# A change to a kernel

A Trainium2 kernel in raw Bass. Each change is traced through the code before it is run; then its result is given, and at the end why.

## The inputs

The reference program's inputs, by name, type and shape:

~~~text
x: float32 [32, 128, 128]
cond_1024: float32 [32, 128]
ctx_1024: float32 [32, 77, 128]
L0_xcond_W_mod: float32 [128, 768]
L0_xcond_b_mod: float32 [768]
L0_xcond_W_qkv: float32 [128, 384]
L0_xcond_b_qkv: float32 [384]
L0_xcond_W_proj: float32 [128, 128]
L0_xcond_b_proj: float32 [128]
L0_xcond_W_qc: float32 [128, 128]
L0_xcond_b_qc: float32 [128]
L0_xcond_W_kvc: float32 [128, 256]
L0_xcond_b_kvc: float32 [256]
L0_xcond_W_cproj: float32 [128, 128]
L0_xcond_b_cproj: float32 [128]
L0_xcond_W_mlp1: float32 [128, 512]
L0_xcond_b_mlp1: float32 [512]
L0_xcond_W_mlp2: float32 [512, 128]
L0_xcond_b_mlp2: float32 [128]
~~~

## The kernel

This version passes the check below. Parts that the changes do not touch are left out, as marked.

~~~python
from contextlib import ExitStack
import concourse.bass as bass
from concourse import mybir
B, T, C = 32, 128, 128
H, D = 16, 8
S = 77
F = 512
G = 2
NPAIR = B // G
GT, GS = G * T, G * S
NF = F // 128
MG = 4
NGRP = B // MG
# ... lines 14 to 19 stand in the diff
HALF = 64
KROWS = 62
ROWSTEP = 8
NM = H // 2
# ... lines 24 to 39 left out
MISC = [("max_c1", "back3", 0), ("proj_c", "back4", 1),
# ... lines 41 to 52 left out
        self.par = k % 2
# ... lines 54 to 56 left out
    def first(self, m=1):
        return isinstance(self.n, int) and self.n < m
# ... lines 59 to 72 left out
    def last(self, n=0):
# ... lines 74 to 77 left out
        at = next(n for n, (name, _, unit) in enumerate(uses) if (name, unit) == (stream, u))
# ... lines 79 to 89 left out
        slot, at = self, names.index(name)
# ... lines 91 to 99 left out
LOOP = (2, (NPAIR - 2) // 2)
def slots(engine, emit, between=None):
# ... lines 102 to 110 left out
def block_kernel(nc, x, cond, ctx, w_mod, b_mod, w_qkv, b_qkv, w_proj, b_proj, w_qc, b_qc, w_kvc, b_kvc,
# ... lines 112 to 115 left out
    with es:
        def sb(name, shape, dt=f32):
            return es.enter_context(nc.sbuf_tensor(name, shape, dt))
        def pairbuf(name, shape, dt=f32):
            return [sb(f"{name}{i}", shape, dt) for i in range(2)]
        sems = {}
# ... lines 122 to 124 left out
        xs = sb("xs", [T, B, C])
        ctx_sb = sb("ctx_sb", [S, B, C])
        cond_sb = sb("cond_sb", [B, C])
        wmod_sb = sb("wmod_sb", [C, 6 * C])
        wqkv_sb = sb("wqkv_sb", [C, 3 * C])
        wproj_sb = sb("wproj_sb", [C, C])
        wqc_sb = sb("wqc_sb", [C, C])
        wkvc_sb = sb("wkvc_sb", [C, 2 * C])
        wcproj_sb = sb("wcproj_sb", [C, C])
        w1_sb = sb("w1_sb", [C, F])
        w2_sb = sb("w2_sb", [128, NF, C])
        wdh = sb("wdh", [C, 4, C])
        bmod_sb = sb("bmod_sb", [C, 6])
        bdh = sb("bdh", [C, 4])
        bv_sb = sb("bv_sb", [C, 2])
        bo_sb = sb("bo_sb", [C, 3])
        b1_sb = sb("b1_sb", [128, NF])
        bo2 = sb("bo2", [C, 2])
        ident = sb("ident", [128, 128])
        ident16 = sb("ident16", [128, 128], bf16)
        condT = sb("condT", [C, B])
# ... lines 146 to 152 stand in the diff
        qk_st = pairbuf("qk_st", [128, NM, 2, GT], bf16)
        qkc_st = pairbuf("qkc_st", [128, NM, 2, GT], bf16)
        v_m = pairbuf("v_m", [T, G, H, 32])
        vc_m = pairbuf("vc_m", [T, G, H, 32])
        ln = {}
        for kind, rows in (("x", T), ("ctx", S), ("x1", T)):
# ... lines 159 to 165 left out
        qkcp = sb("qkcp", [C, 2, 3, GT], bf16)
# ... lines 167 to 180 left out
        for kind in ("s", "c"):
            att[kind] = dict(sum=sb(f"{kind}_sum", [128, G, 2, T]),
                             rden=sb(f"{kind}_rden", [T, 2 * G, 8]),
                             o=sb(f"{kind}_o", [T, 2 * G, 8, D]))
# ... lines 185 to 195 stand in the diff
        m_ve = sb("m_ve", [T, MG])
# ... lines 197 to 203 left out
        wide = [es.enter_context(nc.psum_tensor(f"wide{i}", [128, 2, 512], f32)) for i in range(2)]
        ps_max, ps_st = wide
        ps_o = es.enter_context(nc.psum_tensor("ps_o", [128, 512], f32))
# ... lines 207 to 220 stand in the diff
                     "m_stats_set m_mv_set m_ve_set m_rstd_set m_n_set m_nt_ps m_nT_set m_h_ps m_hT_set m_y_ps "
# ... lines 222 to 228 left out
        def w(eng, name, value):
            eng.wait_ge(sems[name], value)
# ... lines 231 to 244 left out
        def batches(p):
            return bass.ds(2 * p.n, G) if not isinstance(p.n, int) else slice(2 * p.n, 2 * p.n + G)
# ... lines 247 to 251 left out
        u32 = mybir.dt.uint32
        block = es.enter_context(nc.Block())
        @block.sync
        def _(sp):
            def o_rows(src):
                return src.rearrange("(j r m) c -> r j m c", r=2, m=2 * D)
            def halves(n, src, at, name):
                for s_ in range(2):
# ... lines 260 to 291 stand in the diff
                        sp.dma_start(dst[c:128:ROWSTEP], parts[:].rearrange("c a p t -> c (a p) t")[:, a:b + 4:b + 3 - a]
# ... lines 293 to 297 left out
            def slot(s):
# ... lines 299 to 330 left out
                if a:
                    w(sp, "qk1_set", a.n + 1)
                    stack(qk_st[a.par], qkp, f"qk_in{a.par}", 1)
                    w(sp, "qk2_set", a.n + 1)
                    stack(qk_st[a.par], qkp, f"qk_in{a.par}", 2)
                if f:
# ... lines 337 to 348 stand in the diff
                    sp.dma_start(w1_sb[:], w_mlp1).then_inc(sems["w12_in"], 16)
                    sp.dma_start(w2_sb[:], w_mlp2.rearrange("(k f) c -> f k c", k=NF)).then_inc(sems["w12_in"], 16)
            slots(sp, slot, between)
            def store(g, par):
                w(sp, "m_out_set", g + 1)
                src = m_out[par][:]
                at = bass.ds(g, 1) if not isinstance(g, int) else slice(g, g + 1)
                dst = out.rearrange("(g b) t c -> g t b c", b=MG)[at].rearrange("o t b c -> t (o b) c")
                sp.dma_start(dst, src).then_inc(sems[f"out{par}"], 16)
# ... lines 358 to 363 left out
        def _(pool):
            nc.gpsimd.memset(ident[:], 0.0).then_inc(sems["z_pool"], 1)
            pool.wait_ge(sems["z_pool"], 1)
            nc.gpsimd.affine_select(out=ident[:], in_=ident[:], compare_op=ALU.not_equal, fill=1.0, base=0,
                                    pattern=[[-1, 128]], channel_multiplier=1).then_inc(sems["z_pool"], 1)
            pool.wait_ge(sems["z_pool"], 2)
            nc.gpsimd.tensor_copy(ident16[:], ident[:]).then_inc(sems["id_set"], 1)
# ... lines 371 to 376 stand in the diff
                nc.gpsimd.tensor_tensor(L["ve"][:], L["mv"][:, :, 1], eps_sb[0:L["rows"], 0:G],
                                        ALU.add).then_inc(sems[f"{kind}_ve_set"], 1)
# ... lines 379 to 383 left out
            def halves(p, rest, dst, name):
                nc.gpsimd.tensor_copy(dst[1], rest).then_inc(sems[f"{name}1_set"], 1)
                w(pool, f"{name}1_set", p.n + 1)
                nc.gpsimd.tensor_tensor(dst[2], rest, dst[1], ALU.subtract).then_inc(sems[f"{name}2_set"], 1)
            def parts(p, whole, dst, rest, ready, name, loaded):
# ... lines 389 to 395 left out
                w(pool, f"{name}h_set", p.n + 1)
# ... lines 397 to 409 stand in the diff
                hold(pool, counted, NU * p.n + 2 * b + 2)
                nc.gpsimd.tensor_copy(nmt[:, b, 0], mxt[:, b]).then_inc(sems[high], 1)
                w(pool, high, 2 * p.n + b + 1)
                nc.gpsimd.tensor_tensor(nmt[:, b, 1], mxt[:, b], nmt[:, b, 0], ALU.subtract).then_inc(sems[both], 1)
            def m_rstd_step(g):
                w(pool, "m_mv_set", g + 1)
                nc.gpsimd.tensor_tensor(m_ve[:], m_mv[:, :, 1], eps_sb[:, 0:MG], ALU.add).then_inc(sems["m_ve_set"], 1)
                w(pool, "m_ve_set", g + 1)
# ... lines 418 to 435 stand in the diff
                    parts(f, qcx[:], [qkcp[:, 0, n] for n in range(3)], qcr[:], "qc0_set", "qc", "qkc_in")
                if s.last(2):
                    m_rstd_step(0)
# ... lines 439 to 447 stand in the diff
                    split_max(h, 1, mx, nm, "mx_set", "nmh_set", "nm_set", "mts_ps")
                if a:
                    if not a.first():
                        q = a.shift(-1)
# ... lines 452 to 463 stand in the diff
                    rstd("x", far)
                if d:
                    parts(d, kcx[:].rearrange("c (b k) -> c b k", b=G), key_parts,
# ... lines 467 to 496 stand in the diff
        @block.vector
# ... lines 498 to 535 stand in the diff
                    last = nc.vector.bn_stats(L["stats"][:, b], src(b))
# ... lines 537 to 543 left out
            def normalise(kind, p, src, taken):
# ... lines 545 to 548 left out
                for b in range(G):
# ... lines 550 to 560 stand in the diff
            def ctx_of(p):
                return lambda b: ctx_sb[:, batch(p, b)].rearrange("t o c -> t (o c)")
            def maxima(p, u, ready, mxt, keys, done, split):
# ... lines 564 to 568 left out
                nc.vector.reduce_max(mxt[:, b].rearrange("q (x r) -> q r x", r=2)[:, r], src, AX.X,
                                     negate=True).then_inc(sems[done], 1)
            def attention_out(p, kind, job, ready, rden_name, name, taken):
                src = ps_misc[BANK[job]][:].rearrange("q (r m x) -> q r m x", r=2 * G, x=2 * D)
                w(dve, ready, p.n + 1)
                nc.vector.reciprocal(att[kind]["rden"][:], src[:, :, :, D]).then_inc(sems[rden_name], 1)
# ... lines 575 to 577 left out
                nc.vector.tensor_tensor(att[kind]["o"][:], src[:, :, :, 0:D],
                                        att[kind]["rden"][:].unsqueeze(3).to_broadcast([T, 2 * G, 8, D]),
                                        ALU.mult).then_inc(sems[name], 1)
            def rest(psum, bias, part, dst):
                return nc.vector.scalar_tensor_tensor(dst, psum, bias, part, ALU.add, ALU.subtract)
            def residual(p, ready, job, name):
                w(dve, ready, p.n + 1)
# ... lines 585 to 600 stand in the diff
                at = bass.ds(MG * g + b, 1) if not isinstance(g, int) else slice(MG * g + b, MG * g + b + 1)
                return xs[:, at].rearrange("t o c -> t (o c)")
# ... lines 603 to 619 left out
            def m_residual(g, par, first=False):
# ... lines 621 to 623 left out
                nc.vector.tensor_tensor(m_out[par][:], xs[:, group(g)],
                                        ps_yt[:, :].rearrange("t (b c) -> t b c", b=MG), ALU.add).then_inc(sems["m_out_set"], 1)
            def slot(s):
                far, a, h, d, f, e, z = (s.pair(n) for n in ("far", "ahead", "here", "back1", "back2", "back3", "back4"))
                for t in range(BEATS):
                    if t == 3 and s.last(2):
                        dve.wait_ge(sems["x2_set"], NPAIR - 3)
# ... lines 631 to 634 left out
                        residual(z, "projc_ps", "proj_c", "x2_set")
# ... lines 636 to 642 stand in the diff
                        aggregate("x1", d)
# ... lines 644 to 653 left out
                    if t == 4 and a:
# ... lines 655 to 657 left out
                        rest(ps_misc[BANK["qk"]][:, 0:GT], bdh[:, 0:1], qkp[:, 0, 0], qkr[:, 0])
                        rest(ps_misc[BANK["qk"]][:, GT:2 * GT], bdh[:, 1:2], qkp[:, 1, 0],
                             qkr[:, 1]).then_inc(sems["qkr_set"], 1)
# ... lines 661 to 685 stand in the diff
            m_residual(0, 0, True)
# ... lines 687 to 693 left out
            m_residual(NGRP - 2, 0)
# ... lines 695 to 702 stand in the diff
                    w(act, pv, NU * p.n + u - 1)
                nc.scalar.activation(dst[u % 2][:].rearrange("k x q -> k (x q)"), ps_st[:].rearrange("k s x -> k (s x)"),
# ... lines 705 to 736 left out
                    act.wait_ge(sems["b1_in"], 16)
# ... lines 738 to 741 left out
            def m_gate(g, par, first=False):
                w(act, "m_y_ps", g + 1)
                for b in range(MG):
                    last = nc.scalar.activation(m_y[par][:, b * T:(b + 1) * T], ps_y[:, b * T:(b + 1) * T], ACT.Identity,
                                                bias=one(gb_m, g, b), scale=one(mod[:, 5], g, b))
                last.then_inc(sems["m_y_set"], 1)
            def spread(n, src):
                w(act, "gbc_ps", n + 1)
                nc.scalar.activation(gate_bc[:, 4 * n:4 * n + 4].rearrange("p b c -> p (b c)"), src,
                                     ACT.Copy).then_inc(sems["gbc_set"], 1)
            def slot(s):
                a, h, d, f, e, z = (s.pair(n) for n in ("ahead", "here", "back1", "back2", "back3", "back4"))
                for t in range(BEATS):
                    if t == 6 and s.last(2):
                        m_modulate(0, 0, True)
                    if t == 3 and s.last(1):
# ... lines 758 to 767 stand in the diff
                        w(act, "qc_ps", f.n + 1)
                        if f.first():
                            act.wait_ge(sems["bc_in"], 16 * 4)
                        else:
                            w(act, "qcr_set", f.n)
                        nc.scalar.activation(qcx[:], ps_misc[BANK["q_c"]][:, 0:GT], ACT.Identity,
                                             bias=bdh[:, 2:3]).then_inc(sems["qc0_set"], 1)
# ... lines 775 to 781 left out
                            act.wait_ge(sems["mod_set"], 1)
# ... lines 783 to 798 left out
                            act.wait_ge(sems["bd_in"], 16 * 4)
# ... lines 800 to 811 left out
                            act.wait_ge(sems["zvc_set"], 1)
                            act.wait_ge(sems["bc_in"], 16 * 4)
# ... lines 814 to 819 left out
                    if t == 7 and d:
                        w(act, "x1t_ps", d.n + 1)
                        nc.scalar.activation(x1T[:], ps_misc[BANK["x1_t"]][:, 0:GT], ACT.Copy).then_inc(sems["x1T_set"], 1)
# ... lines 823 to 828 left out
                    if use:
# ... lines 830 to 835 stand in the diff
                            act.wait_ge(sems["zv_set"], 1)
                        if not a.first(2):
                            w(act, "pv_ps", NU * (a.n - 1))
                        values(v_m[a.par], T, ps_misc[BANK["v"]][:, 0:G * C]).then_inc(sems["v_set"], 1)
# ... lines 840 to 862 left out
        def _(pe):
            mm, tr = nc.tensor.matmul, nc.tensor.transpose
            pe.wait_ge(sems["id_set"], 1)
            pe.wait_ge(sems["wm_in"], 16 * 2)
            tr(ps_max[:, 0, 0:B], cond_sb[:], ident[0:B, 0:B]).then_inc(sems["cond_t"], 1)
# ... lines 868 to 874 stand in the diff
                    job, p = before
# ... lines 876 to 878 left out
            def scores(p, u, st, keys, counted):
                b, r = divmod(u, 2)
                for j in range(4):
                    for s_ in range(2):
                        lo, m = HALF * s_, 2 * j + r
# ... lines 884 to 887 left out
            def scores_t(p, u, st, counted):
                b, r = divmod(u, 2)
                for j in range(4):
                    for s_ in range(2):
                        lo, m = HALF * s_, 2 * j + r
# ... lines 893 to 896 left out
            def values(p, u, probs, vt, counted):
                b, r = divmod(u, 2)
                at = u * T
                for s_ in range(2):
                    for j in range(4):
                        last = mm(ps_o[32 * j:32 * j + 32, at:at + T], vt[p.par][:, b, 4 * j + 2 * r + s_],
# ... lines 903 to 915 stand in the diff
# ... lines 916 to 929 left out
                    pe.wait_ge(sems["w12_in"], 16 * 2)
# ... lines 931 to 949 left out
            def slot(s):
# ... lines 951 to 979 left out
                for t in range(BEATS):
# ... lines 981 to 988 left out
                    if use:
# ... lines 990 to 993 left out
                        scores(p, u, qkc_st, S, "smaxc_ps")
                    use = s.unit(self_exp(t))
                    if use:
# ... lines 997 to 1003 stand in the diff
# ... lines 1004 to 1033 left out
                    if s.last(1):
                        if t in (0, 1):
                            pe.wait_ge(sems["mxc_set"], NU * NPAIR)
# ... lines 1037 to 1039 left out
                        if t in (5, 6):
                            pe.wait_ge(sems["expc_set"], NU * NPAIR)
# ... lines 1042 to 1044 left out
                    if t == 0 and e:
                        max_t("max_c1", e, 1, nmc, "nmc_set", "mtc_ps")
                    if t == 0 and z:
# ... lines 1048 to 1054 stand in the diff
                                last = mm(dst[i:i + 32, b * C:(b + 1) * C], ocT[:, b * T + i:b * T + i + 32], wcproj_sb[:],
# ... lines 1056 to 1063 stand in the diff
                    if t == 2 and h:
                        max_t("max_s0", h, 0, nm, "nm_set", "mts_ps")
                    if t == 2 and d:
                        flip_sums("o_t", "s", d, "sum_set", "ot_ps")
                    def rows_v():
                        dst = bank(s, "v")
                        for b in range(G):
                            last = mm(dst[:, b * C:(b + 1) * C], xmT[:, b * T:(b + 1) * T], wqkv_sb[:, 2 * C:3 * C],
                                      start=True, stop=True)
                        last.then_inc(sems["v_ps"], 1)
# ... lines 1074 to 1080 stand in the diff
                        w(pe, "xmT_set", a.n + 1)
# ... lines 1082 to 1094 left out
                    if t == 4 and d:
                        dst = bank(s, "proj")
                        w(pe, "oT_set", d.n + 1)
# ... lines 1098 to 1109 stand in the diff
                            for i in range(0, S, 32):
                                n = min(32, S - i)
# ... lines 1112 to 1120 left out
                    if t == 7 and e:
# ... lines 1122 to 1143 stand in the diff
            pe.wait_ge(sems["sumc_set"], NPAIR)
            m_down(0, 0, True)
            m_up(1, 1, chunks=range(2, NF))
            pe.wait_ge(sems["x2_set"], NPAIR)
# ... lines 1148 to 1181 left out
~~~

## The check

Each version is built for the chip and then run in the instruction-level simulator with its race detector on. The run must end, and the outputs must be finite and agree with the reference within bounds. A version can fail by a data race, a semaphore race, a deadlock, NaN or inf, wrong values, a read of memory that it has not written, or a refusal by the build. The simulator fills memory that was never written with NaN and refuses most reads of bytes that still belong to an earlier tile. The race detector takes semaphore waits and drains, with what follows from them, as order. Queue order serves between TensorE's matmuls and transposes, except in the row-tile case below; on another engine it does not order a compute instruction's write after an earlier compute instruction's read, whatever the distance. It also counts as data races, when nothing orders them, two engines on one PSUM bank and 32-partition quadrant, reads included; two matmuls from different row tiles of one tiling mode into one bank and quadrant; and two Pool instructions in which different Q7 cores both read or both write the same 16 partitions, the cores being counted from each operand's start partition. A wait on an engine's compute instruction covers its earlier compute instructions. Most reads of SBUF or PSUM bytes last written under another tensor's name are refused, padding included.

## Change 1, to the kernel above

~~~diff
--- before.py
+++ after.py
@@ -14,6 +14,8 @@
 NU = 4
 BEATS = 2 * NU
 EPS = 1e-6
+NG = 2 * B + 1
+PIECES = [0, G, B // 4, B // 2, 3 * B // 4, B]
 SCALE = float(D) ** -0.5
 COMBOS = [(0, 0), (0, 1), (1, 0), (1, 1), (0, 2), (2, 0)]
 NCMB = len(COMBOS)
@@ -146,7 +148,6 @@
         tanh_c = sb("tanh_c", [C, B])
         siluT = sb("siluT", [C, B])
         mod = sb("mod", [C, 6, B])
-        bo_bc = sb("bo_bc", [128, C])
         gb_m = sb("gb_m", [C, B])
         eps_sb = sb("eps_sb", [128, MG])
         mhalf = sb("mhalf", [128, MG])
@@ -185,11 +186,13 @@
         oT = sb("oT", [C, GT])
         ocT = sb("ocT", [C, GT])
         gate_bc = sb("gate_bc", [128, B, C])
-        gb_bc = sb("gb_bc", [128, B, C])
+        gsrc = sb("gsrc", [C, NG])
+        gres = sb("gres", [C, NG])
+        g3 = sb("g3", [C, 3, NG], bf16)
+        g_rows = sb("g_rows", [128, 3, C], bf16)
+        sel = sb("sel", [128, B], bf16)
+        selp = sb("selp", [128, G], bf16)
         wg = sb("wg", [C, G, C])
-        bc3 = sb("bc3", [C, 3], bf16)
-        bcr = sb("bcr", [C, 1])
-        bc_rows = sb("bc_rows", [128, C], bf16)
         ones = sb("ones", [128, T], bf16)
         m_stats = sb("m_stats", [T, MG, 6])
         m_mv = sb("m_mv", [T, MG, 2])
@@ -207,14 +210,14 @@
         ps_misc = [es.enter_context(nc.psum_tensor(f"ps_misc{i}", [128, 512], f32)) for i in range(3)]
         ps_nt, ps_y, ps_yt = ps_misc[2], ps_o, ps_misc[0]
         ps_h = [wide[k // 2][:, k % 2] for k in range(4)]
-        for name in ("w_in wm_in wq_in bm_in bd_in b_in bc_in b1_in w12_in x_in0 x_in1 x_in2 x_in3 c_in0 c_in1 c_in2 c_in3 z_pool z_dve zq_set zk_set zv_set zvc_set "
-                     "pad_set id_set wdh_set cond_t condT_set "
-                     "tanh_set sig_set silu_set mod_ps mod_set bo_ps bo_set gb_set bc1_set bcr_set bc2_set bc3_set bc_ps bc_set "
+        for name in ("w_in wm_in wq_in bm_in bd_in b_in bc_in b1_in w12_in wc_in x_in0 x_in1 x_in2 x_in3 x_in4 c_in0 c_in1 c_in2 c_in3 c_in4 z_pool z_dve zq_set zk_set zv_set zvc_set "
+                     "pad_set id_set wdh_set wdc_set cond_t condT_set "
+                     "tanh_set sig_set silu_set mod_ps mod_set bo_ps bo_set gb_set gsrc_set g1_set gr_set g2_set g3_set g_ps g_set sel_set "
                      "xt_ps qk_ps v_ps ctxt_ps kvc_ps proj_ps x1t_ps qc_ps projc_ps mts_ps mtc_ps "
                      "smax_ps smaxc_ps st_ps stc_ps pv_ps pvc_ps ot_ps obt_ps oct_ps obct_ps "
                      "xmT_set qk0_set v_set cT_set kvc0_set x1T_set qc0_set exp_set expc_set "
                      "sum_set sumc_set oT_set ocT_set "
-                     "qch_set kch_set gbt_set gbc_ps gbc_set wg_set xb_set qkr_set kcr_set qcr_set mx_set mxc_set nmh_set nm_set nmch_set nmc_set nmT_set "
+                     "qch_set kch_set gbc_ps gbc_set wg_set qkr_set kcr_set qcr_set mx_set mxc_set nmh_set nm_set nmch_set nmc_set nmT_set "
                      "nmcT_set rden_set o_set rdenc_set oc_set x1_set x2_set "
                      "qk1_set qk2_set kc1_set kc2_set qc1_set qc2_set "
                      "qk_in0 qk_in1 qkc_in0 qkc_in1 m_in00 m_in01 m_in10 m_in11 mc_in00 mc_in01 mc_in10 mc_in11 "
@@ -260,32 +263,22 @@
                     sp.dma_start(bdh[HALF * s_:HALF * (s_ + 1), n:n + 1],
                                  src[at:at + C].rearrange("(m s d o) -> s d m o", s=2, d=D, o=1)[s_]
                                  ).then_inc(sems[name], 16)
-            q4 = B // 4
-            def load(n):
-                sp.dma_start(xs[:, n * q4:(n + 1) * q4],
-                             x[n * q4:(n + 1) * q4].rearrange("b t c -> t b c")).then_inc(sems[f"x_in{n}"], 16)
-                sp.dma_start(ctx_sb[:, n * q4:(n + 1) * q4],
-                             ctx[n * q4:(n + 1) * q4].rearrange("b t c -> t b c")).then_inc(sems[f"c_in{n}"], 16)
+            def load_x(n):
+                lo, hi = PIECES[n:n + 2]
+                sp.dma_start(xs[:, lo:hi], x[lo:hi].rearrange("b t c -> t b c")).then_inc(sems[f"x_in{n}"], 16)
+            def load_c(n):
+                lo, hi = PIECES[n:n + 2]
+                sp.dma_start(ctx_sb[:, lo:hi], ctx[lo:hi].rearrange("b t c -> t b c")).then_inc(sems[f"c_in{n}"], 16)
             sp.dma_start(cond_sb[:], cond).then_inc(sems["wm_in"], 16)
             sp.dma_start(wmod_sb[:], w_mod).then_inc(sems["wm_in"], 16)
-            load(0)
+            load_x(0)
             sp.dma_start(wqkv_sb[:], w_qkv).then_inc(sems["wq_in"], 16)
-            with nc.allow_non_contiguous_dma(reason="bias columns"):
-                sp.dma_start(bmod_sb[:], b_mod.rearrange("(k c) -> c k", k=6)).then_inc(sems["bm_in"], 16)
-                halves(0, b_qkv, 0, "bd_in")
-                halves(1, b_qkv, C, "bd_in")
+            load_x(1)
+            for r in range(2):
+                sp.dma_start(wcproj_sb[r * C // 2:(r + 1) * C // 2], o_rows(w_cproj)[r]).then_inc(sems["w_in"], 16)
             for dst, src in ((wqc_sb, w_qc), (wkvc_sb, w_kvc)):
-                sp.dma_start(dst[:], src).then_inc(sems["wq_in"], 16)
-            for dst, src in ((wproj_sb, w_proj), (wcproj_sb, w_cproj)):
-                for r in range(2):
-                    sp.dma_start(dst[r * C // 2:(r + 1) * C // 2], o_rows(src)[r]).then_inc(sems["w_in"], 16)
-            with nc.allow_non_contiguous_dma(reason="bias columns"):
-                for n, (src, at) in enumerate(((b_qkv, 2 * C), (b_kvc, C))):
-                    for r in range(2):
-                        sp.dma_start(bv_sb[r * C // 2:(r + 1) * C // 2, n:n + 1],
-                                     o_rows(src[at:at + C].rearrange("(c o) -> c o", o=1))[r]).then_inc(sems["b_in"], 16)
-                for n, src in enumerate((b_proj, b_cproj, b_mlp2)):
-                    sp.dma_start(bo_sb[:, n:n + 1], src.rearrange("(c o) -> c o", o=1)).then_inc(sems["b_in"], 16)
+                sp.dma_start(dst[:], src).then_inc(sems["wc_in"], 16)
+            load_c(0)
             def stack(dst, parts, name, last):
                 for c, (a, b) in enumerate(COMBOS):
                     if max(a, b) == last:
@@ -337,12 +330,19 @@
                     w(sp, "nmcT_set", 2 * f.n + 1)
                     max_rows(qkc_st[f.par], 0, nmcT, f"mc_in{f.par}0")
             def between(s):
-                if -1 <= s <= 1:
-                    load(s + 2)
                 if s == -1:
                     with nc.allow_non_contiguous_dma(reason="bias columns"):
                         halves(2, b_qc, 0, "bc_in")
                         halves(3, b_kvc, 0, "bc_in")
+                    load_c(1)
+                    load_x(2)
+                if s == 0:
+                    load_x(3)
+                    load_c(2)
+                if s == 1:
+                    load_x(4)
+                    load_c(3)
+                    load_c(4)
                 if s == 1:
                     with nc.allow_non_contiguous_dma(reason="bias columns"):
                         sp.dma_start(b1_sb[:], b_mlp1.rearrange("(k c) -> c k", k=NF)).then_inc(sems["b1_in"], 16)
@@ -371,6 +371,21 @@
             nc.gpsimd.memset(eps_sb[:], EPS).then_inc(sems["z_pool"], 1)
             nc.gpsimd.memset(mhalf[:], -0.5).then_inc(sems["z_pool"], 1)
             pool.wait_ge(sems["z_pool"], 4)
+            for par in range(2):
+                nc.gpsimd.memset(qk_st[par][:, :, 1].bitcast(u32), 0x3F803F80).then_inc(sems["zk_set"], 1)
+            nc.gpsimd.tensor_tensor(sel[:], ident16[:, 0:B], ident16[:, B:2 * B], ALU.add).then_inc(sems["sel_set"], 1)
+            for vt in vc_m:
+                nc.gpsimd.memset(vt[:], 0.0).then_inc(sems["z_pool"], 1)
+            pool.wait_ge(sems["sel_set"], 1)
+            nc.gpsimd.tensor_tensor(sel[:], sel[:], ident16[:, 2 * B:3 * B], ALU.add).then_inc(sems["sel_set"], 1)
+            nc.gpsimd.memset(ones[:], 1.0)
+            nc.gpsimd.memset(g_rows[:], 0.0).then_inc(sems["sel_set"], 1)
+            pool.wait_ge(sems["z_pool"], 6)
+            for vt in vc_m:
+                for s_ in range(2):
+                    last = nc.gpsimd.memset(vt[0:S].rearrange("t b (m s) n -> t (b m) s n", s=2)[
+                        :, :, s_, 2 * D * s_ + D:2 * D * s_ + D + 1], 1.0)
+            last.then_inc(sems["zvc_set"], 1)
             def rstd(kind, p):
                 L = ln[kind]
                 w(pool, f"{kind}_mv_set", p.n + 1)
@@ -397,13 +412,6 @@
                 nc.gpsimd.tensor_tensor(rest, whole, dst[0], ALU.subtract).then_inc(sems[f"{name}r_set"], 1)
                 hold(pool, f"{name}r_set", p.n + 1)
                 halves(p, rest, dst, name)
-            def bias_rows(n):
-                if n == 0:
-                    w(pool, "bc_set", 1)
-                if n % 2 == 0:
-                    w(pool, "gbc_set", n // 2 + 1)
-                nc.gpsimd.tensor_tensor(gb_bc[:, 2 * n:2 * n + 2], gate_bc[:, 2 * n:2 * n + 2],
-                                        bo_bc[:].unsqueeze(1).to_broadcast([128, G, C]), ALU.mult).then_inc(sems["gbt_set"], 1)
             def split_max(p, b, mxt, nmt, counted, high, both, taken):
                 if not p.first():
                     w(pool, taken, 2 * p.n + b - 1)
@@ -418,18 +426,12 @@
                 nc.gpsimd.tensor_tensor(m_rstd[:], m_ve[:], mhalf[:, 0:MG], ALU.pow).then_inc(sems["m_rstd_set"], 1)
             def gated(p):
                 if p.first():
-                    w(pool, "gbc_set", 1)
+                    w(pool, "gbc_set", 2 * NF)
                 else:
                     w(pool, "proj_ps", p.n)
-                    if isinstance(p.n, int) and p.n == 1:
-                        w(pool, "gbc_set", 8)
+                nc.gpsimd.tensor_tensor(selp[:], sel[:, batches(p)], ones[:, 0:G], ALU.mult)
                 nc.gpsimd.tensor_tensor(wg[:], wproj_sb[:].unsqueeze(1).to_broadcast([C, G, C]), gate_bc[:, batches(p)],
                                         ALU.mult).then_inc(sems["wg_set"], 1)
-                w(pool, "x_n_set", p.n + 1)
-                if isinstance(p.n, int):
-                    w(pool, "gbt_set", min(p.n + 1, NPAIR))
-                nc.gpsimd.tensor_tensor(xs[:, batches(p)], xs[:, batches(p)], gb_bc[:, batches(p)],
-                                        ALU.add).then_inc(sems["xb_set"], 1)
             def slot(s):
                 far, a, h, d, f = (s.pair(n) for n in ("far", "ahead", "here", "back1", "back2"))
                 if f:
@@ -439,9 +441,6 @@
                 if h:
                     split_max(h, 0, mx, nm, "mx_set", "nmh_set", "nm_set", "mts_ps")
                     rstd("ctx", h)
-                early = isinstance(s.i, int) and 1 <= 2 * s.i + s.k <= 3
-                if early:
-                    bias_rows(4 * (2 * s.i + s.k))
                 if d:
                     gated(d)
                 if h:
@@ -452,12 +451,8 @@
                         w(pool, f"qk_in{q.par}", 16 * NCMB * (q.turn + 1))
                     hold(pool, "qkr_set", a.n + 1)
                     halves(a, qkr[:], [qkp[:, :, n] for n in range(3)], "qk")
-                if early:
-                    bias_rows(4 * (2 * s.i + s.k) + 1)
                 if d:
                     rstd("x1", d)
-                if early:
-                    bias_rows(4 * (2 * s.i + s.k) + 2)
                 if f:
                     split_max(f, 0, mxc, nmc, "mxc_set", "nmch_set", "nmc_set", "mtc_ps")
                 if far:
@@ -467,30 +462,21 @@
                           kcr[:].rearrange("c (b k) -> c b k", b=G), "kvc0_set", "kc", "qkc_in")
                 if f:
                     split_max(f, 1, mxc, nmc, "mxc_set", "nmch_set", "nmc_set", "mtc_ps")
-                if early:
-                    bias_rows(4 * (2 * s.i + s.k) + 3)
-                if h and h.first():
-                    for n in range(4):
-                        bias_rows(n)
-                if isinstance(s.i, int) and 2 * s.i + s.k == 3:
-                    w(pool, "gbt_set", NPAIR)
-                if far:
-                    if far.first():
-                        pool.wait_ge(sems["wq_in"], 16 * 3)
-                        for n, (src, at) in enumerate(((wqkv_sb, 0), (wqkv_sb, C), (wqc_sb, 0), (wkvc_sb, 0))):
-                            for s_ in range(2):
-                                last = nc.gpsimd.tensor_copy(
-                                    wdh[:, n, HALF * s_:HALF * (s_ + 1)].rearrange("c (d m) -> c d m", d=D),
-                                    src[:, at:at + C].rearrange("c (m s d) -> c s d m", s=2, d=D)[:, s_])
-                            last.then_inc(sems["wdh_set"], 1)
-                        for par in range(2):
-                            nc.gpsimd.memset(qk_st[par][:, :, 1].bitcast(u32), 0x3F803F80).then_inc(sems["zk_set"], 1)
-                        for par in range(2):
-                            nc.gpsimd.memset(qkc_st[par][:, :, 1].bitcast(u32), 0).then_inc(sems["z_pool"], 1)
-                        pool.wait_ge(sems["z_pool"], 6)
-                        for par in range(2):
-                            nc.gpsimd.memset(qkc_st[par][:, :, 1].rearrange("c m (b k) -> c m b k", b=G)[:, :, :, 0:S],
-                                             1.0).then_inc(sems["zk_set"], 1)
+                if a and a.first():
+                    pool.wait_ge(sems["wc_in"], 16 * 2)
+                    for n, src in ((2, wqc_sb), (3, wkvc_sb)):
+                        for s_ in range(2):
+                            last = nc.gpsimd.tensor_copy(
+                                wdh[:, n, HALF * s_:HALF * (s_ + 1)].rearrange("c (d m) -> c d m", d=D),
+                                src[:, 0:C].rearrange("c (m s d) -> c s d m", s=2, d=D)[:, s_])
+                        last.then_inc(sems["wdc_set"], 1)
+                    for par in range(2):
+                        nc.gpsimd.memset(qkc_st[par][:, :, 1].bitcast(u32), 0).then_inc(sems["z_pool"], 1)
+                    nc.gpsimd.memset(qkcp[:].bitcast(u32), 0).then_inc(sems["pad_set"], 1)
+                    pool.wait_ge(sems["z_pool"], 8)
+                    for par in range(2):
+                        nc.gpsimd.memset(qkc_st[par][:, :, 1].rearrange("c m (b k) -> c m b k", b=G)[:, :, :, 0:S],
+                                         1.0).then_inc(sems["zk_set"], 1)
             slots(pool, slot)
             with pool.Fori(1, NGRP) as g:
                 m_rstd_step(g)
@@ -498,38 +484,58 @@
         def _(dve):
             for st in qk_st:
                 nc.vector.memset(st[:, :, 0].bitcast(u32), 0).then_inc(sems["zq_set"], 1)
+            for vt in v_m:
+                nc.vector.memset(vt[:], 0.0).then_inc(sems["z_dve"], 1)
             dve.wait_ge(sems["cond_t"], 1)
             nc.vector.tensor_copy(condT[:], ps_max[:, 0, 0:B]).then_inc(sems["condT_set"], 1)
             dve.wait_ge(sems["tanh_set"], 1)
             nc.vector.tensor_scalar(tanh_c[:], tanh_c[:], 0.5, 0.5, ALU.mult, ALU.add).then_inc(sems["sig_set"], 1)
             dve.wait_ge(sems["sig_set"], 1)
             nc.vector.tensor_tensor(siluT[:], tanh_c[:], condT[:], ALU.mult).then_inc(sems["silu_set"], 1)
-            def tables():
-                dve.wait_ge(sems["mod_ps"], 1)
+            def tables(ks, n):
+                dve.wait_ge(sems["mod_ps"], n)
                 dve.wait_ge(sems["bm_in"], 16)
-                for k in range(6):
+                for k in ks:
                     last = nc.vector.tensor_scalar(mod[:, k], ps_max[:, 0, k * B:(k + 1) * B], bmod_sb[:, k:k + 1],
                                                    1.0 if k in (1, 4) else 0.0, ALU.add, ALU.add)
                 last.then_inc(sems["mod_set"], 1)
-            def bias_tables():
+            def head_columns():
+                dve.wait_ge(sems["wq_in"], 16)
+                for n in range(2):
+                    for s_ in range(2):
+                        last = nc.vector.tensor_copy(
+                            wdh[:, n, HALF * s_:HALF * (s_ + 1)].rearrange("c (d m) -> c d m", d=D),
+                            wqkv_sb[:, n * C:(n + 1) * C].rearrange("c (m s d) -> c s d m", s=2, d=D)[:, s_])
+                last.then_inc(sems["wdh_set"], 1)
+            def key_sums():
+                dve.wait_ge(sems["z_dve"], 2)
+                for vt in v_m:
+                    for s_ in range(2):
+                        last = nc.vector.memset(vt[:].rearrange("t b (m s) n -> t (b m) s n", s=2)[
+                            :, :, s_, 2 * D * s_ + D:2 * D * s_ + D + 1], 1.0)
+                last.then_inc(sems["zv_set"], 1)
+            def gate_rows():
+                dve.wait_ge(sems["mod_set"], 2)
+                nc.vector.tensor_copy(gsrc[:, 0:B], mod[:, 2])
                 dve.wait_ge(sems["bo_ps"], 1)
-                nc.vector.tensor_tensor(bo2[:], ps_misc[2][:, 0:2], bo_sb[:, 0:2], ALU.add).then_inc(sems["bo_set"], 1)
+                nc.vector.tensor_tensor(bo2[:], ps_max[:, 1, 0:2], bo_sb[:, 0:2], ALU.add).then_inc(sems["bo_set"], 1)
+                nc.vector.tensor_scalar(gb_m[:], mod[:, 5], bo_sb[:, 2:3], None, ALU.mult).then_inc(sems["gb_set"], 1)
                 dve.wait_ge(sems["bo_set"], 1)
-                dve.wait_ge(sems["mod_set"], 1)
-                nc.vector.tensor_scalar(gb_m[:], mod[:, 5], bo_sb[:, 2:3], None, ALU.mult).then_inc(sems["gb_set"], 1)
-                nc.vector.tensor_copy(bc3[:, 0:1], bo2[:, 1:2]).then_inc(sems["bc1_set"], 1)
-                dve.wait_ge(sems["bc1_set"], 1)
-                nc.vector.tensor_tensor(bcr[:], bo2[:, 1:2], bc3[:, 0:1], ALU.subtract).then_inc(sems["bcr_set"], 1)
-                dve.wait_ge(sems["bcr_set"], 1)
-                nc.vector.tensor_copy(bc3[:, 1:2], bcr[:]).then_inc(sems["bc2_set"], 1)
-                dve.wait_ge(sems["bc2_set"], 1)
-                nc.vector.tensor_tensor(bc3[:, 2:3], bcr[:], bc3[:, 1:2], ALU.subtract).then_inc(sems["bc3_set"], 1)
-                nc.vector.memset(ones[:], 1.0)
-                nc.vector.memset(bc_rows[:], 0.0).then_inc(sems["z_dve"], 1)
-                dve.wait_ge(sems["bc_ps"], 1)
-                dve.wait_ge(sems["z_dve"], 2)
-                nc.vector.tensor_copy(bo_bc[:], ps_misc[2][:, C:2 * C])
-                nc.vector.tensor_copy(bc_rows[0:3], ps_misc[2][:].bitcast(bf16)[0:3, 0:C]).then_inc(sems["bc_set"], 1)
+                nc.vector.tensor_scalar(gsrc[:, B:2 * B], mod[:, 2], bo2[:, 0:1], None, ALU.mult)
+                nc.vector.tensor_copy(gsrc[:, 2 * B:NG], bo2[:, 1:2]).then_inc(sems["gsrc_set"], 1)
+                dve.wait_ge(sems["gsrc_set"], 1)
+                nc.vector.tensor_copy(g3[:, 0], gsrc[:]).then_inc(sems["g1_set"], 1)
+                dve.wait_ge(sems["g1_set"], 1)
+                nc.vector.tensor_tensor(gres[:], gsrc[:], g3[:, 0], ALU.subtract).then_inc(sems["gr_set"], 1)
+                dve.wait_ge(sems["gr_set"], 1)
+                nc.vector.tensor_copy(g3[:, 1], gres[:]).then_inc(sems["g2_set"], 1)
+                dve.wait_ge(sems["g2_set"], 1)
+                nc.vector.tensor_tensor(g3[:, 2], gres[:], g3[:, 1], ALU.subtract).then_inc(sems["g3_set"], 1)
+                dve.wait_ge(sems["g_ps"], 1)
+                dve.wait_ge(sems["sel_set"], 3)
+                rows = ps_max[:, 1].bitcast(bf16)
+                nc.vector.tensor_copy(g_rows[0:3 * B, 0:2].rearrange("r n c -> r (n c)"), rows[0:3 * B, C:3 * C])
+                nc.vector.tensor_copy(g_rows[0:3, 2], rows[0:3, 3 * C:4 * C]).then_inc(sems["g_set"], 1)
             def stats(kind, p, src):
                 L = ln[kind]
                 for b in range(G):
@@ -550,11 +556,9 @@
                     last = nc.vector.tensor_scalar(L["xn"][:, b], src(b), L["mv"][:, b, 0:1], L["rstd"][:, b:b + 1],
                                                    ALU.subtract, ALU.mult)
                 last.then_inc(sems[f"{kind}_n_set"], 1)
-            def arrived(name, p, rest_at):
-                if p.first():
-                    dve.wait_ge(sems[f"{name}0"], 16)
-                elif isinstance(p.n, int) and p.n == rest_at:
-                    for n in range(1, 4):
+            def arrived(name, p, pieces):
+                if isinstance(p.n, int) and p.n in pieces:
+                    for n in pieces[p.n]:
                         dve.wait_ge(sems[f"{name}{n}"], 16)
             def x_of(p):
                 return lambda b: xs[:, batch(p, b)].rearrange("t o c -> t (o c)")
@@ -585,16 +589,6 @@
                 nc.vector.tensor_tensor(xs[:, batches(p)], xs[:, batches(p)],
                                         ps_misc[BANK[job]][:, 0:GT].rearrange("t (b c) -> t b c", b=G),
                                         ALU.add).then_inc(sems[name], 1)
-            def around(tiles, keys, n, done):
-                for vt in tiles:
-                    last = nc.vector.memset(vt[:], 0.0)
-                last.then_inc(sems["z_dve"], 1)
-                dve.wait_ge(sems["z_dve"], n)
-                for vt in tiles:
-                    for s_ in range(2):
-                        last = nc.vector.memset(vt[0:keys].rearrange("t b (m s) n -> t (b m) s n", s=2)[
-                            :, :, s_, 2 * D * s_ + D:2 * D * s_ + D + 1], 1.0)
-                last.then_inc(sems[done], 1)
             def group(g):
                 return bass.ds(MG * g, MG) if not isinstance(g, int) else slice(MG * g, MG * g + MG)
             def one(g, b):
@@ -636,7 +630,6 @@
                     if t == 3 and d:
                         attention_out(d, "s", "o_t", "ot_ps", "rden_set", "o_set", "obt_ps")
                     if t == 5 and d:
-                        w(dve, "xb_set", d.n + 1)
                         residual(d, "proj_ps", "proj", "x1_set")
                         hold(dve, "x1_set", d.n + 1)
                         stats("x1", d, x_of(d))
@@ -661,25 +654,25 @@
                     if t == 0 and a:
                         normalise("x", a, x_of(a), "xt_ps")
                         if a.first():
-                            tables()
-                            around(v_m, T, 1, "zv_set")
+                            tables(range(2, 6), 2)
                             for st in qkc_st:
                                 nc.vector.memset(st[:, :, 0].bitcast(u32), 0).then_inc(sems["zq_set"], 1)
                     if t == 2 and h:
-                        arrived("c_in", h, 2 * LOOP[0] - 1)
+                        arrived("c_in", h, {0: (0,), 1: (1,), 3: (2, 3, 4)})
                         stats("ctx", h, ctx_of(h))
                         aggregate("ctx", h)
                     if t == 1 and far:
-                        arrived("x_in", far, 2 * LOOP[0])
+                        arrived("x_in", far, {0: (0,), 1: (1,), 4: (2,), 5: (3, 4)})
                         stats("x", far, x_of(far))
                         aggregate("x", far)
+                        if far.first():
+                            key_sums()
+                            tables(range(2), 1)
+                            head_columns()
                     if t == 7 and h:
                         normalise("ctx", h, ctx_of(h), "ctxt_ps")
-                    if t == 1 and h and h.first():
-                        bias_tables()
-                    if t == 4 and h and h.first():
-                        nc.vector.memset(qkcp[:].bitcast(u32), 0).then_inc(sems["pad_set"], 1)
-                        around(vc_m, S, 3, "zvc_set")
+                if a and a.first():
+                    gate_rows()
             slots(dve, slot)
             dve.wait_ge(sems["x2_set"], NPAIR)
             m_norm(2, 0)
@@ -695,8 +688,28 @@
             m_residual(NGRP - 1, 1)
         @block.scalar
         def _(act):
+            def o_rows(src):
+                return src.rearrange("(j r m) c -> r j m c", r=2, m=2 * D)
+            def halves(n, src, at, name):
+                for s_ in range(2):
+                    act.dma_start(bdh[HALF * s_:HALF * (s_ + 1), n:n + 1],
+                                  src[at:at + C].rearrange("(m s d o) -> s d m o", s=2, d=D, o=1)[s_]
+                                  ).then_inc(sems[name], 16)
+            with nc.allow_non_contiguous_dma(reason="bias columns"):
+                act.dma_start(bmod_sb[:], b_mod.rearrange("(k c) -> c k", k=6)).then_inc(sems["bm_in"], 16)
+                halves(0, b_qkv, 0, "bd_in")
+                halves(1, b_qkv, C, "bd_in")
             act.wait_ge(sems["condT_set"], 1)
             nc.scalar.activation(tanh_c[:], condT[:], ACT.Tanh, scale=0.5).then_inc(sems["tanh_set"], 1)
+            for r in range(2):
+                act.dma_start(wproj_sb[r * C // 2:(r + 1) * C // 2], o_rows(w_proj)[r]).then_inc(sems["w_in"], 16)
+            with nc.allow_non_contiguous_dma(reason="bias columns"):
+                for n, (src, at) in enumerate(((b_qkv, 2 * C), (b_kvc, C))):
+                    for r in range(2):
+                        act.dma_start(bv_sb[r * C // 2:(r + 1) * C // 2, n:n + 1],
+                                      o_rows(src[at:at + C].rearrange("(c o) -> c o", o=1))[r]).then_inc(sems["b_in"], 16)
+                for n, src in enumerate((b_proj, b_cproj, b_mlp2)):
+                    act.dma_start(bo_sb[:, n:n + 1], src.rearrange("(c o) -> c o", o=1)).then_inc(sems["b_in"], 16)
             def exps(p, u, ready, dst, name, pv):
                 w(act, ready, 2 * (NU * p.n + u + 1))
                 if u >= 2 or not p.first():
@@ -758,10 +771,6 @@
                         m_modulate(1, 1)
                     if t == 5 and s.last(1):
                         m_gelu(0, 0, range(0, 2))
-                    if h and h.first() and t >= 6:
-                        spread(t - 2, ps_misc[2][:])
-                    if d and d.first() and t <= 1:
-                        spread(6 + t, ps_misc[2][:])
                     if t == 0 and z:
                         copy(ocT[:], ps_misc[BANK["obc_t"]][:, 0:GT], "obct_ps", z, "ocT_set", "projc_ps")
                     if t == 0 and f:
@@ -830,6 +839,8 @@
                         exps(*use, "stc_ps", p_c, "expc_set", "pvc_ps")
                     if t == 1 and d:
                         sums(d, "s", ps_o, "pv_ps", "sum_set", "ot_ps")
+                    if t < 4 and h and h.first():
+                        spread(4 + t, ps_st[:, t % 2])
                     if t == 3 + (a.first() if a else 0) and a:
                         w(act, "v_ps", a.n + 1)
                         if a.first():
@@ -868,7 +879,8 @@
             pe.wait_ge(sems["silu_set"], 1)
             for k in range(6):
                 last = mm(ps_max[:, 0, k * B:(k + 1) * B], wmod_sb[:, k * C:(k + 1) * C], siluT[:], start=True, stop=True)
-            last.then_inc(sems["mod_ps"], 1)
+                if k in (1, 5):
+                    last.then_inc(sems["mod_ps"], 1)
             def bank(s, name):
                 before = s.job_before(name)
                 if before:
@@ -903,13 +915,14 @@
                                   probs[u % 2][:, 4 * s_ + j], start=(s_ == 0), stop=(s_ == 1))
                 last.then_inc(sems[counted], 1)
             def spread(n, dst):
-                if n >= 4:
-                    w(pe, "qkr_set", 2)
+                if n == 0:
+                    w(pe, "g_set", 1)
+                    w(pe, "sel_set", 3)
                 if n >= 2:
-                    w(pe, "gbc_set", n - 1 if n < 5 else n)
+                    w(pe, "gbc_set", n - 1)
                 for k in range(4):
                     b = 4 * n + k
-                    last = mm(dst[:, k * C:(k + 1) * C], mod[:, 2, b:b + 1].to_broadcast([C, 128]), ident[:],
+                    last = mm(dst[:, k * C:(k + 1) * C], sel[:, b:b + 1].to_broadcast([128, 128]), g_rows[:, 0],
                               start=True, stop=True)
                 last.then_inc(sems["gbc_ps"], 1)
             def ring_free(s, uses, stream, u, names):
@@ -997,7 +1010,7 @@
                         p, u = use
                         ring_free(s, EXP_RING, "self", u, exp_read)
                         if u == 0 and p.first():
-                            w(pe, "gbc_set", 4)
+                            w(pe, "gbc_set", 8)
                         if u % 2 == 0:
                             w(pe, f"m_in{p.par}{u // 2}", 16 * 2 * (p.turn + 1))
                         scores_t(p, u, qk_st, "st_ps")
@@ -1048,7 +1061,7 @@
                         dst = bank(s, "proj_c")
                         w(pe, "ocT_set", z.n + 1)
                         for i in range(0, T, 32):
-                            mm(dst[i:i + 32, 0:G * C], ones[:, i:i + 32], bc_rows[:].unsqueeze(1).to_broadcast([128, G, C]),
+                            mm(dst[i:i + 32, 0:G * C], ones[:, i:i + 32], g_rows[:, 2].unsqueeze(1).to_broadcast([128, G, C]),
                                start=True, stop=False)
                         for b in range(G):
                             for i in range(0, T, 32):
@@ -1056,8 +1069,6 @@
                                           start=False, stop=(b == G - 1))
                         last.then_inc(sems["projc_ps"], 1)
                     if t == 1 and d:
-                        if d.first():
-                            w(pe, "gbc_set", 8)
                         transposed("ctx_t", "ctx", d, S, "ctxt_ps")
                     if t == 1 and a:
                         transposed("x_t", "x", a, T, "xt_ps")
@@ -1074,7 +1085,7 @@
                     def rows_qk():
                         dst = bank(s, "qk")
                         if a.first():
-                            pe.wait_ge(sems["wdh_set"], 4)
+                            pe.wait_ge(sems["wdh_set"], 1)
                         mm(dst[:, 0:GT], wdh[:, 0], xmT[:], start=True, stop=True)
                         mm(dst[:, GT:2 * GT], wdh[:, 1], xmT[:], start=True, stop=True).then_inc(sems["qk_ps"], 1)
                     if t == 2 and a:
@@ -1098,12 +1109,17 @@
                         w(pe, "wg_set", d.n + 1)
                         for b in range(G):
                             for i in range(0, T, 32):
+                                mm(dst[i:i + 32, b * C:(b + 1) * C], selp[:, b:b + 1].to_broadcast([128, 32]), g_rows[:, 1],
+                                   start=True, stop=False)
+                            for i in range(0, T, 32):
                                 last = mm(dst[i:i + 32, b * C:(b + 1) * C], oT[:, b * T + i:b * T + i + 32], wg[:, b],
-                                          start=True, stop=True)
+                                          start=False, stop=True)
                         last.then_inc(sems["proj_ps"], 1)
                     if t == 5 and d:
                         dst = bank(s, "kv_c")
                         w(pe, "cT_set", d.n + 1)
+                        if d.first():
+                            pe.wait_ge(sems["wdc_set"], 2)
                         for i in range(0, C, 32):
                             mm(dst[i:i + 32, 0:GS], wdh[:, 3, i:i + 32], cT[:], start=True, stop=True)
                         for b in range(G):
@@ -1122,22 +1138,20 @@
                         flip_out("obc_t", "c", e, "oc_set", "obct_ps")
                     if t == 7 and d:
                         project("q_c", d, wdh[:, 2], x1T[:], "x1T_set", "qc_ps")
-                    if h and h.first():
-                        if t == 1:
-                            pe.wait_ge(sems["w_in"], 16 * 4)
-                            pe.wait_ge(sems["b_in"], 16 * 7)
-                            mm(ps_misc[2][:, 0:1], wproj_sb[:], bv_sb[:, 0:1], start=True, stop=True)
-                            mm(ps_misc[2][:, 1:2], wcproj_sb[:], bv_sb[:, 1:2], start=True, stop=True).then_inc(sems["bo_ps"], 1)
-                        if t == 2:
-                            pe.wait_ge(sems["bc3_set"], 1)
-                            mm(ps_misc[2][:, C:2 * C], bo2[:, 0:1].to_broadcast([C, 128]), ident[:], start=True, stop=True)
-                            tr(ps_misc[2][:].bitcast(bf16)[0:3, 0:C], bc3[:], ident16[:]).then_inc(sems["bc_ps"], 1)
-                            pe.wait_ge(sems["bc_set"], 1)
-                        if t >= 5:
-                            spread(t - 1, ps_misc[2])
-                    if d and d.first() and t == 0:
-                        spread(7, ps_misc[2])
+                    if h and h.first() and t < 4:
+                        spread(4 + t, ps_st[:, t % 2])
                 if a and a.first():
+                    pe.wait_ge(sems["mod_set"], 2)
+                    pe.wait_ge(sems["w_in"], 16 * 4)
+                    pe.wait_ge(sems["b_in"], 16 * 7)
+                    mm(ps_max[:, 1, 0:1], wproj_sb[:], bv_sb[:, 0:1], start=True, stop=True)
+                    mm(ps_max[:, 1, 1:2], wcproj_sb[:], bv_sb[:, 1:2], start=True, stop=True).then_inc(sems["bo_ps"], 1)
+                    pe.wait_ge(sems["g3_set"], 1)
+                    rows = ps_max[:, 1].bitcast(bf16)
+                    for n in range(2):
+                        for i in range(3):
+                            tr(rows[i * B:(i + 1) * B, (n + 1) * C:(n + 2) * C], g3[:, i, n * B:(n + 1) * B], ident16[:])
+                    tr(rows[0:3, 3 * C:4 * C], g3[:, :, 2 * B], ident16[:]).then_inc(sems["g_ps"], 1)
                     for n in range(4):
                         spread(n, ps_st[:, n % 2])
             slots(pe, slot)
~~~

### Trace

1. The hunks in order.
 - Constants: adds `NG` = 65 and `PIECES` = [0, 2, 8, 16, 24, 32].
 - Buffers: drops `bo_bc`, `gb_bc`, `bc3`, `bcr`, `bc_rows`; adds `gsrc`, `gres`, `g3`, `g_rows`, `sel`, `selp`.
 - Semaphores: adds `wc_in`, `x_in4`, `c_in4`, `wdc_set`, `g*_set`, `g_ps`, `sel_set`; drops `gbt_set`, `xb_set`, `bc*`.
 - SP: loads go by piece; `w_qc`/`w_kvc` count on `wc_in`; biases and `wproj` move to the ACT queue.
 - Pool: builds `sel`, `vc_m`, `ones`, `g_rows` early; `gated` makes `selp`; `wdh` columns 2, 3, the `qkc_st` fills and the `qkcp` pad move to `a.first()`.
 - DVE: zeroes `v_m`; splits `tables(ks, n)`; adds `head_columns`, `key_sums`, `gate_rows`; `arrived` uses a dictionary.
 - ACT: bias DMAs; `spread(4 + t, ps_st[:, t % 2])` in t 0 to 3.
 - PE: `mod_ps` counted at k = 1 and k = 5; `spread` uses `sel` and `g_rows`; the `proj` bias becomes a matmul; gate rows form in `ps_max[:, 1]`.

2. Pieces. Five loads cover batches 0-1, 2-7, 8-15, 16-23, 24-31. For x, waits at pair 0 (piece 0), pair 1 (piece 1: pairs 1-3), pair 4 (piece 2: pairs 4-7) and pair 5 (pieces 3, 4) precede the first use of each, provided `far.n` is an integer at 5. `LOOP = (2, 7)` makes the loop slots 4 to 13; with far two ahead of here, the loop's far runs 6 to 15, so 5 is a Python integer in slot 3. For ctx, pieces 2 to 4 are awaited at pair 3, before pair 4. Covered.

3. Load counts. `w_in` still totals four DMAs (two SP, two ACT), and `pe.wait_ge(sems["w_in"], 16 * 4)` needs all of them. `b_in` totals 4 + 3 = 7. `bd_in` totals 4. `wc_in` totals 2, matching `16 * 2`. `wq_in` is now one DMA, and `head_columns` asks 16. Any other `wq_in` wait would lie in omitted lines; none is printed.

4. Pool setup. `z_pool` reaches 4 before the block, 6 after the two `vc_m` clears, 8 after the two `qkc_st` clears; the waits at 6 and 8 match. `sel` adds three 32-column slices of `ident16`, so sel[k, b] = 1 where k mod 32 = b for k < 96, else 0. The second add waits for `sel_set` 1. Was `ident16` finished? Its copy precedes the `mhalf` memset on Pool, and the wait at `z_pool` 4 covers earlier Pool instructions. All operands start at partition 0, so each Q7 core keeps its partitions.

5. `gated` reads `ones` and `sel`. Its first trip waits for `gbc_set` 8, which follows a PE wait on `sel_set` 3, so both are written. `selp` carries no increment, but `wg_set` on the next Pool instruction covers it for PE. Later trips wait on `proj_ps`, so PE has finished reading the old `selp`.

6. Gate rows. The six transposes write 32 rows at partitions 0, 32 and 64, bf16 columns 128 to 384; the seventh writes rows 0-2, columns 384 to 512. `bo_ps` data sits in fp32 columns 0-1, bytes 0 to 8, clear of those. DVE reads `bo2` after `bo_ps`, and PE waits for `g3_set`, later on the DVE queue, before it transposes into the same bank. DVE then waits for `g_ps`. That bank is ordered. Rows 96-127 of `g_rows` stay zero from the Pool memset, awaited through `sel_set` 3.

7. `proj` sums. For b = 0, four bias matmuls with `start=True` open quadrants 0-3, then `oT` adds with `start=False`. For b = 1, the new `start=True` clears bits over the whole bank in those quadrants (the Trainium skill's PSUM page states this zero region), but the b = 0 columns are already complete. The values hold.

8. The modulation tables. PE runs, with nothing between the matmuls:
 `for k in range(6): last = mm(ps_max[:, 0, k * B:(k + 1) * B], ...)` and `if k in (1, 5): last.then_inc(sems["mod_ps"], 1)`.
 k = 0 writes columns 0-31; k = 1 writes 32-63 and raises `mod_ps` to 1; k = 2 to 5 write 64-191; k = 5 raises it to 2. All 192 fp32 columns are 768 bytes, within the 2 KiB of `ps_max[:, 0]`, one bank, over all 128 partitions.

9. The early reader. In the first slot that has far, DVE runs `if far.first(): key_sums(); tables(range(2), 1)`, and tables does `dve.wait_ge(sems["mod_ps"], n)` with n = 1, then reads `ps_max[:, 0, 0:32]` and `ps_max[:, 0, 32:64]`. Does anything order this after k = 2 to 5? The preceding DVE waits shown are `cond_t`, `tanh_set`, `sig_set`, `x_in0`, `z_dve` 2, then `mod_ps` 1 and `bm_in`. `cond_t` precedes the matmuls; `mod_ps` 1 comes from PE, but at k = 1, before k = 2 to 5; `silu_set` goes from DVE to PE, the wrong way; the others come from DVE itself, ACT or DMA. The omitted lines of `aggregate` belong to the x statistics; no printed line carries k = 5 there.
 The reverse order is absent too: PE does not wait on DVE between k = 1 and k = 2.

10. Disjoint columns do not rescue the pair. The Trainium skill's PSUM page says that a TensorE write and a VectorE read in one bank and quadrant collide even at different addresses, and that the guard must be by bank and quadrant. The reads at columns 0-63 and the writes at 64-191 share bank and all four quadrants. In the earlier code, `last.then_inc(sems["mod_ps"], 1)` came after k = 5, so the single wait covered all six matmuls; the split removes that cover. The second call, `tables(range(2, 6), 2)`, is ordered after k = 5.

11. Remaining places. `wdh` columns 0-1 are awaited by `wdh_set` 1 in `rows_qk`, columns 2-3 by `wdc_set` 2 before `kv_c` and the later `q_c`. The wait `gbc_set` 8 before the first self `scores_t` needs the four spreads of t 0 to 3 first; `self_exp` is omitted, so its beat is not shown. No printed line makes a cycle.

12. Weighing: the pair of steps 8 to 10 is unordered on every schedule, lies in the preamble and first slot, and is met before anything else under suspicion. The values would otherwise come out right, and no certain deadlock, unwritten read or refused operand appears. The forecast is a data race on the bank of `ps_max[:, 0]`, between the matmuls k = 2 to 5 and the DVE reads of `tables(range(2), 1)`.

Verdict before the run: it fails with a data race (chance of passing: 9 in 100).

### Result

The version failed with a data race.

~~~text
PsumBankConflict: PSUM bank conflict (core 0): DVE READ(wide0) and the earlier PE WRITE(wide0) both use PSUM bank 0, partitions 0-31, and nothing orders them: the earlier instruction is PE instruction #7 and engine DVE is only synchronized with PE instructions through #3.
Prior Instruction I-3338 :  PE Matmult out=[dt.float32@wide0_set+160:[[1024, 128], [1, 32]]] in=[dt.float32@siluT_set:[[32, 128], [1, 32]], dt.float32@wmod_sb_set+640:[[768, 128], [1, 128]]] start_tensor_calc=True stop_tensor_calc=True tile_size=(128, 128) tile_position=(0, 0)  update:S[mod_ps]++1
Current Instruction I-1188 : DVE TensorScalarPtr wait:S[bm_in]>=16 out=[dt.float32@mod_set:[[192, 128], [1, 32]]] in=[dt.float32@wide0_set:[[1024, 128], [1, 32]], dt.float32@bmod_sb_set:[[6, 128], [1, 1]], 0] op0=AluOpType.add reverse0=False op1=AluOpType.add reverse1=False apply_transpose=False is_tensor_scalar_addr=False is_scalar_tensor_tensor=False is_tensor_tensor_scan=False negate_second_output=False 
~~~

## Trying a fix

Steps 8 to 10 found this. PE #7, `wide0` offset 160, is k = 5; PE #3 is k = 1, all that `mod_ps` 1 covers. `TensorScalarPtr` on offset 0 is `tables(range(2), 1)`, k = 0. The early reader needs a bank free of matmuls k = 2 to 5.

~~~diff
--- before.py
+++ after.py
@@ -497,5 +497,5 @@
                 dve.wait_ge(sems["bm_in"], 16)
                 for k in ks:
-                    last = nc.vector.tensor_scalar(mod[:, k], ps_max[:, 0, k * B:(k + 1) * B], bmod_sb[:, k:k + 1],
+                    last = nc.vector.tensor_scalar(mod[:, k], ps_max[:, int(k > 1), k * B:(k + 1) * B], bmod_sb[:, k:k + 1],
                                                    1.0 if k in (1, 4) else 0.0, ALU.add, ALU.add)
                 last.then_inc(sems["mod_set"], 1)
@@ -879,5 +879,5 @@
             pe.wait_ge(sems["silu_set"], 1)
             for k in range(6):
-                last = mm(ps_max[:, 0, k * B:(k + 1) * B], wmod_sb[:, k * C:(k + 1) * C], siluT[:], start=True, stop=True)
+                last = mm(ps_max[:, int(k > 1), k * B:(k + 1) * B], wmod_sb[:, k * C:(k + 1) * C], siluT[:], start=True, stop=True)
                 if k in (1, 5):
                     last.then_inc(sems["mod_ps"], 1)
~~~

Matmuls k = 2 to 5 now write `ps_max[:, 1]`, while the early call reads only `ps_max[:, 0]`. The later call waits for `mod_ps` 2, and PE waits for `mod_set` 2 before `bo_ps` data enters that second bank, so its reuse is ordered. Counts and space stay as they were. The remaining risk is a hidden fault, chiefly the `gbc_set` 8 wait against the left-out beat of `self_exp`. Chance of passing: 77 in 100.

The patched version passed the check.

The pass bears out that `int(k > 1)` in the matmul and the read takes k = 2 to 5 out of the early reader's bank, and that what still shares a bank is ordered by the waits; it was not run on a chip. A separate bank was not the only cure: a wait for `mod_ps` 2 in the early call would also order the pair, but would give up the early start. The patch cures the fault: the later matmuls leave the early reader's bank, no wait is added, and the early table call and both `mod_ps` counts stay. Nothing of the change is given up. The risk named for `gbc_set` 8 did not show in the simulator. No other printed place shows the same slip.

## Why change 1 failed

The deciding rule stands in the check's text and in the Trainium skill's PSUM page: two engines on one bank and quadrant need order, even at disjoint columns. Before the change, the single increment of `mod_ps` came after k = 5, so one wait covered all six matmuls. By that page, a TensorE write and a VectorE read in one bank and quadrant at the same time raise an error, and the read mostly returns wrong data, so a chip is exposed too; whether these accesses overlap in time was not run.

The trace in hindsight. The forecast of a data race was right, and steps 8 to 10 decided it; they hold. Recounted: 65 columns, five pieces, `z_pool` 4, 6 and 8, `w_in` four DMAs, `b_in` seven, 192 columns as 768 bytes. Step 1 is too wide in two places: `bc_in` stays although it lists `bc*` as dropped, and the bias loads counted on `bc_in` and `b1_in` stay on SP. Step 2's far two ahead of here, and its loop slots 4 to 13, rest on left-out lines. Step 11 left the beat of `self_exp` open. The pass of the patched version settles for the simulator the doubts about pieces, gate rows and cycles.

To carry over. When one completion count over several matmuls is split so that a reader may start early, check whether the matmuls still to come share a PSUM bank and any quadrant with the reader, even in other columns, while nothing else orders the two.
